# Projection epilogue moved from ScalarE and Pool to VectorE: bias pre-added to the residual tile, synchronisation rewired, low-weight matmuls widened to 128 rows

A Trainium2 kernel in raw Bass, reviewed for correctness before it was run.

## The reference

~~~python
import numpy as np
import jax
import jax.numpy as jnp
def _softmax(x, axis=-1):
    return jax.nn.softmax(x, axis=axis)
def _gelu(x):
    return jax.nn.gelu(x, approximate=True)
def _silu(x):
    return jax.nn.silu(x)
def _sigmoid(x):
    return jax.nn.sigmoid(x)
def _layernorm(x, axis=-1, eps=1e-05):
    m = jnp.mean(x, axis=axis, keepdims=True)
    v = jnp.var(x, axis=axis, keepdims=True)
    return (x - m) / jnp.sqrt(v + eps)
def _scatter_add(tgt, idx, src, axis=0):
    return tgt.at[idx].add(src)
def _segment_sum(src, seg, n):
    return jax.ops.segment_sum(src, seg, n)
kernel_name = 'mk_conv_preact_d1_conv_nchw384_r2_6287c4'
def setup_inputs(seed: int=0):
    np.random.seed(seed)
    _w = jnp.asarray
    def _rec_inputs():
        import jax
        import jax.numpy as jnp
        _gk = jax.random.key(seed)
        x = -0.0001538 + 1 * jax.random.normal(jax.random.fold_in(_gk, 1), (16, 192, 32, 32), jnp.float32)
        return x
    x = _rec_inputs()
    def _L0_conv_setup():
        import jax, jax.numpy as jnp
        import numpy as np
        DIM = 192
        DIM_HEAD = 32
        NUM_HEAD = DIM // DIM_HEAD
        SCALE = DIM_HEAD ** (-0.5)
        key = jax.random.key(seed)
        k1, k2, k3, k4 = jax.random.split(key, 4)
        x = jax.random.normal(k1, (16, DIM, 32, 32), dtype=jnp.float32)
        qkv_w = jax.random.normal(k2, (3 * DIM, DIM), dtype=jnp.float32) * DIM ** (-0.5)
        proj_w = jax.random.normal(k3, (DIM, DIM), dtype=jnp.float32) * DIM ** (-0.5)
        proj_b = jax.random.normal(k4, (DIM,), dtype=jnp.float32) * 0.01
        return {'x': x, 'qkv_w': qkv_w, 'proj_w': proj_w, 'proj_b': proj_b}
    _L0_conv_all = _L0_conv_setup()
    _L0_conv_in = {k: v for k, v in _L0_conv_all.items() if k in ('qkv_w', 'proj_w', 'proj_b')}
    del _L0_conv_all
    return {'x': x, 'L0_conv_qkv_w': _L0_conv_in['qkv_w'], 'L0_conv_proj_w': _L0_conv_in['proj_w'], 'L0_conv_proj_b': _L0_conv_in['proj_b']}
def reference(x, L0_conv_qkv_w, L0_conv_proj_w, L0_conv_proj_b):
    import jax
    import jax.numpy as jnp
    def _L0_conv_ref(x, qkv_w, proj_w, proj_b):
        import jax, jax.numpy as jnp
        import numpy as np
        DIM = 192
        DIM_HEAD = 32
        NUM_HEAD = DIM // DIM_HEAD
        SCALE = DIM_HEAD ** (-0.5)
        B, C, H, W = x.shape
        N = H * W
        xt = x.reshape(B, C, N).transpose(0, 2, 1)
        qkv = jnp.einsum('bnc,oc->bno', xt, qkv_w)
        qkv = qkv.reshape(B, N, 3, NUM_HEAD, DIM_HEAD).transpose(2, 0, 3, 1, 4)
        q, k, v = (qkv[0], qkv[1], qkv[2])
        attn = jnp.einsum('bhnd,bhmd->bhnm', q, k) * SCALE
        attn = jax.nn.softmax(attn, axis=-1)
        out = jnp.einsum('bhnm,bhmd->bhnd', attn, v)
        out = out.transpose(0, 2, 1, 3).reshape(B, N, C)
        out = jnp.einsum('bnc,oc->bno', out, proj_w) + proj_b
        return out.transpose(0, 2, 1).reshape(B, C, H, W)
    def _gn(v, G=32, eps=1e-05):
        B_, C_, H_, W_ = v.shape
        g = v.reshape(B_, G, C_ // G, H_, W_)
        m = jnp.mean(g, axis=(2, 3, 4), keepdims=True)
        s = jnp.var(g, axis=(2, 3, 4), keepdims=True)
        return ((g - m) / jnp.sqrt(s + eps)).reshape(v.shape)
    def _ln_c(v, eps=1e-06):
        m = jnp.mean(v, axis=1, keepdims=True)
        s = jnp.var(v, axis=1, keepdims=True)
        return (v - m) / jnp.sqrt(s + eps)
    def _ln_t(v, eps=1e-05):
        m = jnp.mean(v, axis=-1, keepdims=True)
        s = jnp.var(v, axis=-1, keepdims=True)
        return (v - m) / jnp.sqrt(s + eps)
    def _to_tokens(v):
        B_, C_, H_, W_ = v.shape
        return v.reshape(B_, C_, H_ * W_).transpose(0, 2, 1)
    def _from_tokens(t, like):
        B_, C_, H_, W_ = like.shape
        return t.transpose(0, 2, 1).reshape(B_, C_, H_, W_)
    x = x + _L0_conv_ref(_gn(x), L0_conv_qkv_w, L0_conv_proj_w, L0_conv_proj_b)
    return x
_drawn_inputs = setup_inputs
def setup_inputs(seed=0):
    import zlib
    import numpy as np
    out = dict(_drawn_inputs(seed))
    spreads = {}
    factors = {'L0_conv_proj_b': 6.007}
    for name, (base, spread) in spreads.items():
        noise = np.random.default_rng([zlib.crc32(name.encode()), seed]).standard_normal(out[name].shape)
        drawn = base * np.exp(spread * noise) if base else spread * noise
        out[name] = jnp.asarray(drawn.astype(out[name].dtype))
    for name, factor in factors.items():
        out[name] = (out[name] * factor).astype(out[name].dtype)
    return out
~~~

## The kernel before

This version passed the check below.

Parts that the change does not touch are left out, as marked.

~~~python
from contextlib import ExitStack
from math import sqrt
import numpy as np
import concourse.bass as bass
from concourse import mybir
F32 = mybir.dt.float32
F16 = mybir.dt.float16
ALU = mybir.AluOpType
ACT = mybir.ActivationFunctionType
AX_X = mybir.AxisListType.X
BATCH = 16
C = 192
H = W = 32
N = H * W
HEADS = 6
D = C // HEADS
GROUPS = 32
GROUP = C // GROUPS
EPS = 1e-5
SCALE = D ** -0.5
P = 128
HALF = 512
HALVES = N // HALF
TILES = N // P
PAIRS = HEADS // 2
SLOTS = PAIRS * TILES
CB = C - P
SCORE_UNITS = 4
SCORE_BANKS = 2
MAX_BANKS = 3
MAX_UNITS = SCORE_UNITS * SLOTS // MAX_BANKS
RING = 4
PAIR_RING = 4
OM = C // 2
STACK = 3 * D
SHIFTED = STACK + 2
SHIFT = 2.0 ** 15
LIMIT = 8192.0
XHAT_MAX = sqrt(GROUP * N)
PROJ_LIMIT = 64.0
LEAD = 12
SHIFT_SLOTS = {5: 1, 13: 2, 21: 0}
STATS_AT = ((16, 1), (16, 3), (17, 1), (17, 3))
AGGREGATE_AT = (20, 2)
MEAN_SLOT, VAR_SLOT = 0, 2
XHAT_AT = ((3, 3), (4, 1), (5, 3), (6, 1), (6, 3), (7, 3), (9, 1), (9, 3))
XLO_SLOTS = (8, 10)
QK_FIRST_SLOTS = (12, 13, 14, 15, 16, 17)
QK_SECOND_SLOTS = (17, 19, 22)
V_SECOND_SLOTS = (14, 15, 18, 20)
V_SLOTS = (7, 8, 11, 14)
QK_SLOTS = (12, 16, 19)
QK_LATE_SLOTS = (3, 4, 6)
PROJ_SLOTS = (17, 18, 20, 22)
EXTRA_SLOTS = (*SHIFT_SLOTS, MEAN_SLOT, VAR_SLOT, *V_SLOTS, *QK_SLOTS, *QK_LATE_SLOTS, *PROJ_SLOTS)
assert len(set(EXTRA_SLOTS)) == len(EXTRA_SLOTS)
STACK_SLOTS = {7: 0, 9: 1, 11: 2}
LOAD_SLOT = 10
PAIR = 2
PAIR_COUNTED = PAIR + 3
PAIRS_A_HEAD = TILES // PAIR
HEADS_TAKEN = TILES
SUMS_TAKEN = TILES + 4
SUMS_SPREAD = TILES + 5
INVERTED = TILES + 6
INV_SPREAD = TILES + 7
DIVIDED = TILES + 11
MOVED = (23, 22, 22)
COUNT_UNIT, HEADS_UNIT, SUMS_UNIT = 3, 2, 3
STATS = 9
XHAT = 8
LO = 2
MOVE = 16
ATTN_MOVES = 4
STACK_MOVES = 6
class Step:
# ... lines 77 to 108 left out
    def made(self, i):
        return (self.b + 2, self.parity) if i < len(self.qk_slots) else (self.b + 1, 1 - self.parity)
    def ordinal(self, slot):
        return self.extras + sum(self.extra(s) is not None for s in range(slot))
    def due(self, s, offset, every):
# ... lines 114 to 121 left out
SPREAD = 4 * HALF // P
SETUP = 19
LOOP_FIRST, LOOP_END = 1, 13
# ... lines 125 to 141 left out
def group_norm_attention(nc, x, qkv_wT, proj_wT, proj_b, group_mean, identity, out):
    with ExitStack() as ctx:
        def sb(name, shape, dt):
            return ctx.enter_context(nc.sbuf_tensor(name, shape, dt))
        def psum(name, shape):
            return ctx.enter_context(nc.psum_tensor(name, shape, F32))
        def sem(name):
            return ctx.enter_context(nc.semaphore(name))
# ... lines 150 to 167 left out
        sums_sb = sb("sums_sb", [P, HALF], F32)
        sums_spread = sb("sums_spread", [P, SPREAD], F32)
        inv_spread = sb("inv_spread", [P, SPREAD], F32)
        inv_rows = nc.dram_tensor("inv_rows", (4, HALF), F32, kind="Internal").ap()
        inv_sb = sb("inv_sb", [P, HALF], F32)
        heads_out = sb("heads_out", [P, HALF], F32)
        heads_hi = sb("heads_hi", [P, HALF], F16)
        heads_lo = sb("heads_lo", [P, HALF], F16)
        attn_a_hi = sb("attn_a_hi", [P, N], F16)
        attn_a_lo = sb("attn_a_lo", [P, N], F16)
        attn_b = sb("attn_b", [P, N], F16)
        x_res = sb("x_res", [OM, 2, N], F32)
        projected = sb("projected", [OM, 2, HALF], F32)
        w_f32 = prob_pairs[:, 0, 0:2, 0:3 * C]
        wp_f32 = prob_pairs[:, 0, 2:4, 0:C]
        w_abs = prob_pairs[:, 1, 0:2, 0:3 * C]
        wp_abs = prob_pairs[:, 1, 2:4, 0:C]
        w_hi = sb("w_hi", [P, 2, 3 * C], F16)
        w_lo = sb("w_lo", [P, 2, 3 * C], F16)
        wp_hi = sb("wp_hi", [P, 2, C], F16)
        wp_lo = sb("wp_lo", [P, 2, C], F16)
        bias = sb("bias", [OM, 2], F32)
        mean_a = sb("mean_a", [P, 2, P], F32)
        mean_b = sb("mean_b", [CB, 2, P], F32)
        ident = sb("ident", [P, P], F32)
# ... lines 193 to 232 left out
        pairs_added = sem("pairs_added")
        heads_done = sem("heads_done")
        sums_done = sem("sums_done")
        heads_taken = sem("heads_taken")
        sums_taken = sem("sums_taken")
        sums_spread_out = sem("sums_spread_out")
        inverted = sem("inverted")
        inv_gathered = sem("inv_gathered")
        inv_broadcast = sem("inv_broadcast")
        divided = sem("divided")
        heads_hi_ready = sem("heads_hi_ready")
        heads_lo_ready = sem("heads_lo_ready")
        proj_taken = sem("proj_taken")
        residual_added = sem("residual_added")
        attn_moved = sem("attn_moved")
        res_loaded = sem("res_loaded")
        y_stored = sem("y_stored")
        block = ctx.enter_context(nc.Block())
        @block.sync
        def _(sp):
            sp.dma_start(w_f32[:, 0, :], qkv_wT[0:P, :]).then_inc(const_loaded, MOVE)
            for r in range(2):
                sp.dma_start(w_f32[CB * r:CB * (r + 1), 1, :], qkv_wT[P:C, :]).then_inc(const_loaded, MOVE)
            sp.dma_start(wp_f32[:, 0, :], proj_wT[0:P, :]).then_inc(const_loaded, MOVE)
            for r in range(2):
                sp.dma_start(wp_f32[CB * r:CB * (r + 1), 1, :], proj_wT[P:C, :]).then_inc(const_loaded, MOVE)
            sp.dma_start(bias[:, :], proj_b).then_inc(const_loaded, MOVE)
            sp.dma_start(ident[:, :], identity).then_inc(const_loaded, MOVE)
            sp.dma_start(mean_a[:, 0, :], group_mean[0:P, 0:P]).then_inc(const_loaded, MOVE)
            sp.dma_start(mean_b[:, 0, :], group_mean[P:C, 0:P]).then_inc(const_loaded, MOVE)
            for r in range(2):
                to = slice(CB * r, CB * (r + 1))
                sp.dma_start(mean_a[:, 1, to], group_mean[0:P, P:C]).then_inc(const_loaded, MOVE)
                sp.dma_start(mean_b[:, 1, to], group_mean[P:C, P:C]).then_inc(const_loaded, MOVE)
            def load_x(j):
                sp.dma_start(x_sb[:, 0, :], x[j, 0:P, :]).then_inc(x_loaded, MOVE)
                for r in range(2):
                    sp.dma_start(x_sb[CB * r:CB * (r + 1), 1, :], x[j, P:C, :]).then_inc(x_loaded, MOVE)
            load_x(0)
            sp.sem_inc(y_stored, MOVE)
# ... lines 273 to 278 left out
            def step(st):
                b = st.b
                for s in range(SLOTS):
                    if s == QK_FIRST_SLOTS[-1] + 1 and not st.follow and st.project_in:
                        sp.wait_ge(extra_freed, st.ordinal(s))
                        for p in range(PAIRS):
                            stack_pair(st.parity, p)
                    if s in STACK_SLOTS and st.late:
                        sp.wait_ge(extra_freed, st.ordinal(QK_LATE_SLOTS[-1]) + 1)
                        stack_pair(1 - st.parity, STACK_SLOTS[s])
                    if s > 0 and st.extra(s - 1) is not None and st.extra(s - 1)[0] == "shift":
# ... lines 290 to 298 left out
                        sp.dma_start(sums_spread[:, :], sums_sb[0:P:D, :]
                                     ).then_inc(sums_spread_out, MOVE)
                    for j, par, p in st.due(s, INV_SPREAD, TILES):
                        k = PAIRS * j + p
                        sp.wait_ge(inverted, k + 1)
                        sp.dma_start(inv_rows[:, :].rearrange("g (q n) -> (g q) n", n=SPREAD),
                                     inv_spread[:, :]).then_inc(inv_gathered, MOVE)
                        sp.wait_ge(inv_gathered, MOVE * (k + 1))
                        sp.dma_start(inv_sb[:, :], inv_rows[:, :].unsqueeze(1).broadcast_to([4, D, HALF])
                                     ).then_inc(inv_broadcast, MOVE)
                    for j, par, p in st.moved(s):
                        if p == 0 and st.tail:
                            sp.wait_ge(residual_added, 4 * b)
                        else:
                            sp.wait_ge(heads_lo_ready, PAIRS * j + p + 1)
                        for half in range(HALVES):
                            n, rows = slice(HALF * half, HALF * (half + 1)), slice(2 * D * half, 2 * D * (half + 1))
                            for lo, (to, row) in enumerate((((attn_a_hi, 0), (attn_a_lo, 0)),
                                                            ((attn_a_hi, 2 * D), (attn_a_lo, 2 * D)),
                                                            ((attn_b, 0), (attn_b, 2 * D)))[p]):
                                sp.dma_start(to[row:row + 2 * D, n],
                                             (heads_hi, heads_lo)[lo][rows, :]).then_inc(attn_moved, MOVE)
                    if s == 4 and st.tail:
                        sp.wait_ge(y_stored, MOVE * b)
                        sp.dma_start(x_res[:, :, :],
                                     x[b - 1, :, :].rearrange("(t p) n -> p t n", p=OM)).then_inc(res_loaded, MOVE)
                    if s == LOAD_SLOT and st.project_in and not (isinstance(b, int) and b + 3 >= BATCH):
                        sp.wait_ge(xhat_ready, XHAT * (b + 3))
                        load_x(b + 3)
                    if s == SLOTS - 1 and st.tail:
                        sp.wait_ge(residual_added, 4 * b)
                        sp.dma_start(out[b - 1, :, :].rearrange("(t p) n -> p t n", p=OM),
                                     x_res[:, :, :]).then_inc(y_stored, MOVE)
            run_steps(sp, step)
            sp.wait_ge(y_stored, MOVE * (BATCH + 1))
        @block.tensor
        def _(pe):
            pe.wait_ge(setup, 5)
            for i in range(4):
                ps = extra_ps[:, 0:C] if i == 3 else (scores_ps[:, i, 0:C] if i < 2 else max_ps[:, 0, 0:C])
                w = (wp_abs[:, :, :] if i == 3 else w_abs[:, :, C * i:C * (i + 1)])
                pe.matmul(ps, ones[:, :], w[:, 0, :], start=True, stop=False)
                last = pe.matmul(ps, ones[0:CB, :], w[0:CB, 1, :], start=False, stop=True)
            last.then_inc(l1_ready, 1)
            def row_max(st, s, u):
# ... lines 344 to 353 left out
                pe.matmul(max_ps[:, bank, :], q_stack[0:STACK, par, h, P * tile:P * (tile + 1)],
                          k_stack[0:STACK, par, h, HALF * half:HALF * (half + 1)],
                          start=True, stop=True).then_inc(max_filled[bank], 1)
            def fill(st, s, part):
                kind, i = st.extra(s)
                g = st.ordinal(s)
                if part == 0 and due(g):
                    pe.wait_ge(extra_freed, g)
                last = None
                if kind == "shift" and part == 0:
                    pe.wait_ge(neg_max_ready, PAIRS * st.shifted(i)[0] + i + 1)
                    last = pe.transpose(extra_ps[0:2 * TILES, 0:P], neg_max[:, :], ident[:, :])
                elif kind in ("mean", "var") and part == 0:
                    pe.wait_ge(stats_step, STATS * (st.b + 2) + (6 if kind == "mean" else 9))
                    for t in range(2):
                        per_chan = (chan_stats[:, 0, 0:1], chan_stats[0:CB, 1, 0:1]) if kind == "mean" else \
# ... lines 370 to 377 left out
                        pe.wait_ge(xlo_ready, LO * (j + 1))
                    o, n = slice(P * t, P * (t + 1)), slice(HALF * half, HALF * (half + 1))
                    last = product(part, extra_ps[:, :], w_hi[:, :, o], w_lo[:, :, o], xhat_a_hi[:, par, n],
                                   xhat_a_lo[:, par, n], xhat_b[:, par, n])
                elif kind == "v":
                    par, o = 1 - st.parity, slice(2 * C, 3 * C)
                    n = slice(P * (2 * i + part), P * (2 * i + part + 1))
                    to = extra_ps[:, C * part:C * (part + 1)]
                    pe.matmul(to, xhat_a_hi[:, par, n], w_hi[:, 0, o], start=True, stop=False)
                    pe.matmul(to, xhat_a_hi[:, par, n], w_lo[:, 0, o], start=False, stop=False)
                    pe.matmul(to, xhat_a_lo[:, par, n], w_hi[:, 0, o], start=False, stop=False)
                    pe.matmul(to, xhat_b[:, par, n], w_hi[:, 1, o], start=False, stop=False)
                    second = pe.matmul(to, xhat_b[0:CB, par, n], w_lo[0:CB, 1, o], start=False, stop=True)
                    last = second if part == 1 else None
                elif kind == "proj":
                    t, half = divmod(i, 2)
                    if i == 0 and part == 0:
                        pe.wait_ge(attn_moved, MOVE * ATTN_MOVES * PAIRS * st.b)
                    o, n = slice(OM * t, OM * (t + 1)), slice(HALF * half, HALF * (half + 1))
                    last = product(part, extra_ps[0:OM, :], wp_hi[:, :, o], wp_lo[:, :, o], attn_a_hi[:, n],
                                   attn_a_lo[:, n], attn_b[:, n])
                if last is not None:
                    last.then_inc(extra_filled, 1)
            def product(part, to, hi, lo, a_hi, a_lo, b):
                if part == 0:
                    pe.matmul(to, hi[:, 0, :], a_hi, start=True, stop=False)
                    pe.matmul(to, lo[:, 0, :], a_hi, start=False, stop=False)
                    pe.matmul(to, hi[:, 0, :], a_lo, start=False, stop=False)
                    return None
                pe.matmul(to, hi[:, 1, :], b, start=False, stop=False)
                return pe.matmul(to, lo[0:CB, 1, :], b[0:CB, :], start=False, stop=True)
            def score(st, s, u):
                p, tile = divmod(s, TILES)
                a, half = divmod(u, 2)
                h, g = 2 * p + a, SCORE_UNITS * (SLOTS * st.b + s) + u
                if tile == 0 and u == 0:
                    pe.wait_ge(shift_moved, MOVE * 2 * (PAIRS * st.b + p + 1))
                if due(g - SCORE_BANKS + 1):
                    pe.wait_ge(probs_ready, g - SCORE_BANKS + 1)
                pe.matmul(scores_ps[:, u_bank(s, u), :],
                          k_stack[0:SHIFTED, st.parity, h, P * tile:P * (tile + 1)],
                          q_stack[0:SHIFTED, st.parity, h, HALF * half:HALF * (half + 1)],
                          start=True, stop=True).then_inc(scores_ready, 1)
            def weigh(b, par, s):
                p, tile = divmod(s, TILES)
# ... lines 423 to 447 left out
            def step(st):
                for s in range(SLOTS):
                    for u in range(SCORE_UNITS):
# ... lines 451 to 457 left out
                        if u >= 2 and st.extra(s) is not None:
                            fill(st, s, u - 2)
                        if u == COUNT_UNIT:
                            for j, par, q in st.due(s, PAIR_COUNTED, PAIR):
                                count(j, q)
                        if st.maxed(s) is not None:
                            row_max(st, s, u)
            run_steps(pe, step)
        @block.scalar
        def _(act):
            def take(st, s):
                kind, i = s > 0 and st.extra(s - 1) or (None, 0)
                if kind in ("qk", "v", "proj"):
                    g = st.ordinal(s - 1)
                    act.wait_ge(extra_filled, g + 1)
                if kind == "qk":
                    t, half = divmod(i, 2)
                    if i == 0 and due(st.b + 2):
                        for p in range(PAIRS):
                            act.wait_ge(stacked[p], MOVE * STACK_MOVES * (st.b + 2))
                    nc.scalar.copy(qk_hi[:, t, HALF * half:HALF * (half + 1)],
                                   extra_ps[:, :]).then_inc(qk_hi_ready, 1)
                elif kind == "v":
                    nc.scalar.copy(v_sb[:, 1 - st.parity, 2 * i:2 * i + 2, :].rearrange("p t c -> p (t c)"),
                                   extra_ps[:, 0:2 * C]).then_inc(extra_freed, 1)
                elif kind == "proj":
                    if i >= 2:
                        act.wait_ge(residual_added, 4 * (st.b - 1) + i - 1)
                    elif i == 0:
                        act.wait_ge(res_loaded, MOVE * st.b)
                    nc.scalar.activation(projected[:, i % 2, :], extra_ps[0:OM, :], ACT.Identity,
                                         bias=bias[:, i // 2:i // 2 + 1], scale=proj_unscale[0:OM, 0:1]
                                         ).then_inc(extra_freed, 1)
            def split_heads(st, s):
                for j, par, p in st.due(s, DIVIDED + 1, TILES):
                    k = PAIRS * j + p
                    act.wait_ge(divided, k + 1)
                    if due(k):
                        act.wait_ge(attn_moved, MOVE * ATTN_MOVES * k)
                    nc.scalar.copy(heads_hi[:, :], heads_out[:, :]).then_inc(heads_hi_ready, 1)
            def normalise(st, k):
                t, hi, half = k // 4, k // 2 % 2, k % 2
                if k == 0:
                    act.wait_ge(rstd_step, 2 * (st.b + 3))
                    if due(st.b + 2):
                        act.wait_ge(xlo_ready, LO * (st.b + 2))
                n = slice(HALF * half, HALF * (half + 1))
                to = (xhat[:, t, n], (xhat_a_hi, xhat_b)[t][:, st.parity, n])[hi]
                nc.scalar.activation(to, x_sb[:, t, n], ACT.Identity, bias=neg_mu_rstd[:, t:t + 1],
                                     scale=rstd[:, t:t + 1]).then_inc(xhat_ready, 1)
            def copy_heads(st, s):
                for j, par, p in st.due(s, HEADS_TAKEN, TILES):
                    k = PAIRS * j + p
                    act.wait_ge(heads_done, TILES * (k + 1))
                    if due(k - 1):
                        act.wait_ge(divided, k - 1)
                    nc.scalar.copy(heads_sb[:, (par + p) % 2, :], heads_ps[:, :]).then_inc(heads_taken, 1)
            def copy_sums(st, s):
                for j, par, p in st.due(s, SUMS_TAKEN, TILES):
                    k = PAIRS * j + p
                    act.wait_ge(sums_done, PAIRS_A_HEAD * (k + 1))
                    if due(k):
                        act.wait_ge(sums_spread_out, MOVE * k)
                    nc.scalar.copy(sums_sb[:, :], sums_ps[:, :]).then_inc(sums_taken, 1)
            def between(st, s, u):
# ... lines 523 to 530 left out
            def step(st):
                for s in range(SLOTS):
                    take(st, s)
                    if st.attend:
                        for u in range(SCORE_UNITS):
                            a, half = divmod(u, 2)
                            g = SCORE_UNITS * (SLOTS * st.b + s) + u
                            if u == 0 and due(SLOTS * st.b + s - RING + 1):
                                act.wait_ge(heads_done, SLOTS * st.b + s - RING + 1)
                                act.wait_ge(pairs_added, 2 * (SLOTS // 2 * st.b + (s - RING) // 2 + 1))
                            act.wait_ge(scores_ready, g + 1)
                            nc.scalar.activation(probs[:, a, s % RING, HALF * half:HALF * (half + 1)],
                                                 scores_ps[:, u_bank(s, u), :], ACT.Exp,
                                                 scale=exp_scale[:, 0:1]).then_inc(probs_ready, 1)
                            between(st, s, u)
                    else:
# ... lines 547 to 550 left out
        def _(pool):
            nc.gpsimd.memset(k_stack[STACK:SHIFTED, :, :, :], SHIFT).then_inc(shift_set, 1)
            def step(st):
                for s in range(SLOTS):
                    if st.project_in and s == VAR_SLOT:
                        pool.wait_ge(extra_freed, st.ordinal(s) + 1)
                        nc.gpsimd.tensor_tensor(rstd[:, :], var_eps[:, :], minus_half[:, :],
                                                ALU.pow).then_inc(rstd_step, 1)
                        pool.wait_ge(rstd_step, 2 * (st.b + 2) + 1)
                        nc.gpsimd.tensor_tensor(neg_mu_rstd[:, :], neg_mu[:, :], rstd[:, :],
                                                ALU.mult).then_inc(rstd_step, 1)
                    if st.project_in and s == XLO_SLOTS[0]:
                        pool.wait_ge(xhat_ready, XHAT * (st.b + 2) + XHAT // 2)
                        nc.gpsimd.tensor_tensor(xhat_a_lo[:, st.parity, :], xhat[:, 0, :],
                                                xhat_a_hi[:, st.parity, :], ALU.subtract).then_inc(xlo_ready, 1)
                    if st.project_in and s == XLO_SLOTS[1]:
                        pool.wait_ge(xhat_ready, XHAT * (st.b + 3))
                        if st.attend:
                            pool.wait_ge(pairs_added, 2 * (SLOTS // 2 * st.b + s // 2))
                        else:
                            pool.wait_ge(xlo_ready, 2 * (st.b + 2) + 1)
                        nc.gpsimd.tensor_tensor(xhat_b[CB:P, st.parity, :], xhat[CB:P, 1, :],
                                                xhat_b[CB:P, st.parity, :], ALU.subtract).then_inc(xlo_ready, 1)
                        pool.wait_ge(xlo_ready, 2 * (st.b + 3))
                    for j, par, p in st.due(s, DIVIDED, TILES):
                        k = PAIRS * j + p
                        pool.wait_ge(inv_broadcast, MOVE * (k + 1))
                        if due(k):
                            pool.wait_ge(heads_lo_ready, k)
                        nc.gpsimd.tensor_tensor(heads_out[:, :], heads_sb[:, (par + p) % 2, :], inv_sb[:, :],
                                                ALU.mult).then_inc(divided, 1)
                    for j, par, p in st.due(s, DIVIDED + 2, TILES):
                        k = PAIRS * j + p
                        pool.wait_ge(heads_hi_ready, k + 1)
                        nc.gpsimd.tensor_tensor(heads_lo[:, :], heads_out[:, :], heads_hi[:, :],
                                                ALU.subtract).then_inc(heads_lo_ready, 1)
                    if st.tail and s - 1 in PROJ_SLOTS:
                        i = PROJ_SLOTS.index(s - 1)
                        t, half = divmod(i, 2)
                        pool.wait_ge(extra_freed, st.ordinal(s - 1) + 1)
                        if i == 0:
                            pool.wait_ge(res_loaded, MOVE * st.b)
                        n = slice(HALF * half, HALF * (half + 1))
                        nc.gpsimd.tensor_tensor(x_res[:, t, n], projected[:, i % 2, :], x_res[:, t, n],
                                                ALU.add).then_inc(residual_added, 1)
                    if st.attend and s % 2 == 1:
                        j = s // 2
                        for a in range(2):
                            pool.wait_ge(probs_ready, SCORE_UNITS * (SLOTS * st.b + s) + 2 * (a + 1))
                            counted = SLOTS // PAIR * st.b + j - PAIR_RING + 1
                            if a == 0 and due(counted):
                                pool.wait_ge(sums_done, counted)
                            nc.gpsimd.tensor_tensor(prob_pairs[:, a, j % PAIR_RING, :],
                                                    probs[:, a, (s - 1) % RING, :],
                                                    probs[:, a, s % RING, :], ALU.add).then_inc(pairs_added, 1)
            run_steps(pool, step)
        @block.vector
        def _(dve):
            nc.vector.memset(minus_half[:, :], -0.5)
            nc.vector.memset(ones[:, :], 1.0).then_inc(setup, 1)
            dve.wait_ge(const_loaded, MOVE * 14)
            for t in range(2):
                for w, absolute in ((w_f32, w_abs), (wp_f32, wp_abs)):
                    nc.vector.scalar_tensor_tensor(out=absolute[:, t, :], in0=w[:, t, :], scalar=-1.0,
                                                   in1=w[:, t, :], op0=ALU.mult,
                                                   op1=ALU.max).then_inc(setup, 1)
            dve.wait_ge(l1_ready, 1)
            nc.vector.tensor_reduce(l1_max[:, 0:2], scores_ps[:, 0:2, 0:C], AX_X, ALU.max).then_inc(setup, 1)
            nc.vector.tensor_reduce(l1_max[:, 2:3], max_ps[:, 0, 0:C], AX_X, ALU.max).then_inc(setup, 1)
            nc.vector.tensor_reduce(l1_max[:, 3:4], extra_ps[:, 0:C], AX_X, ALU.max).then_inc(setup, 1)
            dve.wait_ge(setup, 8)
            nc.vector.tensor_scalar(unscale[:, 0:3], l1_max[:, 0:3], XHAT_MAX / LIMIT, 1e-30,
                                    ALU.mult, ALU.max).then_inc(setup, 1)
            nc.vector.tensor_scalar(unscale[:, 3:4], l1_max[:, 3:4], 1.0 / PROJ_LIMIT, 1e-30,
                                    ALU.mult, ALU.max).then_inc(setup, 1)
            dve.wait_ge(setup, 10)
            nc.vector.reciprocal(rescale[:, :], unscale[:, :]).then_inc(setup, 1)
            nc.vector.tensor_scalar(exp_scale[:, :], unscale[:, 0:1], unscale[:, 1:2], SCALE,
                                    ALU.mult, ALU.mult)
            nc.vector.tensor_scalar(proj_unscale[:, :], unscale[:, 2:3], unscale[:, 3:4], None, ALU.mult)
            dve.wait_ge(setup, 11)
            for i in range(3):
                sec = slice(C * i, C * (i + 1))
                nc.vector.tensor_scalar(w_f32[:, :, sec], w_f32[:, :, sec], rescale[:, i:i + 1], None,
                                        ALU.mult).then_inc(setup, 1)
            nc.vector.tensor_scalar(wp_f32[:, :, :], wp_f32[:, :, :], rescale[:, 3:4], None,
                                    ALU.mult).then_inc(setup, 1)
            dve.wait_ge(setup, 15)
            nc.vector.tensor_copy(w_hi[:, :, :], w_f32[:, :, :]).then_inc(setup, 1)
            nc.vector.tensor_copy(wp_hi[:, :, :], wp_f32[:, :, :]).then_inc(setup, 1)
            dve.wait_ge(setup, 17)
            nc.vector.tensor_tensor(w_lo[:, :, :], w_f32[:, :, :], w_hi[:, :, :], ALU.subtract).then_inc(setup, 1)
            nc.vector.tensor_tensor(wp_lo[:, :, :], wp_f32[:, :, :], wp_hi[:, :, :],
                                    ALU.subtract).then_inc(setup, 1)
            def half_statistics(st, n):
                t, half = divmod(n, 2)
                if n == 0:
                    dve.wait_ge(x_loaded, MOVE * 3 * (st.b + 4))
                nc.vector.bn_stats(half_stats[:, t, half, :],
                                   x_sb[:, t, HALF * half:HALF * (half + 1)]).then_inc(stats_step, 1)
            def statistics(st):
                dve.wait_ge(stats_step, STATS * (st.b + 3) + 4)
                dve.sem_inc(halves_seen, 1)
                for t in range(2):
                    nc.vector.bn_aggr(chan_stats[:, t, :],
                                      half_stats[:, t, :, :].rearrange("p a b -> p (a b)")).then_inc(stats_step, 1)
            def row_max(st, s, u):
# ... lines 658 to 661 left out
                turn, bank = divmod(SCORE_UNITS * s + u, MAX_BANKS)
                dve.wait_ge(max_filled[bank], MAX_UNITS * j + turn + 1)
                if tile == 0 and u == 0 and due(k):
                    dve.wait_ge(neg_max_ready, k)
                nc.vector.tensor_reduce(half_max[:, a, tile, half:half + 1], max_ps[:, bank, :], AX_X,
                                        ALU.max).then_inc(max_read[bank], 1)
            def read(st, s):
                kind, i = st.extra(s)
                g = st.ordinal(s)
                if kind == "shift":
                    k = PAIRS * st.shifted(i)[0] + i
                    dve.wait_ge(extra_filled, g + 1)
                    if due(k):
                        dve.wait_ge(shift_moved, MOVE * 2 * k)
                    turned = extra_ps[0:2 * TILES, 0:P]
                    nc.vector.tensor_scalar(shift_rows[:, 0, :], turned, 1.0 / SHIFT, None,
                                            ALU.mult).then_inc(shift_step, 1)
                    dve.wait_ge(shift_step, 2 * k + 1)
                    nc.vector.scalar_tensor_tensor(out=shift_rows[:, 1, :], in0=turned, scalar=1.0 / SHIFT,
                                                   in1=shift_rows[:, 0, :], op0=ALU.mult,
                                                   op1=ALU.subtract).then_inc(shift_step, 1)
                    dve.wait_ge(shift_step, 2 * k + 2)
                    dve.sem_inc(extra_freed, 1)
                elif kind == "mean":
                    j = st.b + 2
                    dve.wait_ge(extra_filled, g + 1)
                    nc.vector.tensor_tensor(mu_off[:, :], chan_stats[:, :, 0], extra_ps[:, 0:2],
                                            ALU.subtract).then_inc(stats_step, 1)
                    nc.vector.tensor_scalar(neg_mu[:, :], extra_ps[:, 0:2], -1.0, None,
                                            ALU.mult).then_inc(extra_freed, 1)
                    dve.wait_ge(stats_step, STATS * j + 7)
                    nc.vector.tensor_tensor(mu_off2[:, :], mu_off[:, :], mu_off[:, :],
                                            ALU.mult).then_inc(stats_step, 1)
                    dve.wait_ge(stats_step, STATS * j + 8)
                    nc.vector.tensor_tensor(chan_var[:, :], chan_stats[:, :, 1], mu_off2[:, :],
                                            ALU.add).then_inc(stats_step, 1)
                elif kind == "var":
                    dve.wait_ge(extra_filled, g + 1)
                    nc.vector.tensor_scalar(var_eps[:, :], extra_ps[:, 0:2], EPS, None,
                                            ALU.add).then_inc(extra_freed, 1)
                elif kind == "qk":
                    t, half = divmod(i, 2)
                    n = slice(HALF * half, HALF * (half + 1))
                    dve.wait_ge(qk_hi_ready, 6 * st.made(i)[0] + i + 1)
                    nc.vector.tensor_tensor(qk_lo[:, t, n], extra_ps[:, :], qk_hi[:, t, n],
                                            ALU.subtract).then_inc(extra_freed, 1)
            def step(st):
                for s in range(SLOTS):
                    for u in range(SCORE_UNITS):
                        if u == 0 and s > 0 and st.extra(s - 1) is not None:
                            read(st, s - 1)
                        if st.take_stats and (s, u) in STATS_AT:
                            half_statistics(st, STATS_AT.index((s, u)))
# ... lines 715 to 718 left out
                    for j, par, p in st.due(s, INVERTED, TILES):
                        k = PAIRS * j + p
                        dve.wait_ge(sums_spread_out, MOVE * (k + 1))
                        if due(k):
                            dve.wait_ge(inv_gathered, MOVE * k)
                        nc.vector.reciprocal(inv_spread[:, :], sums_spread[:, :]).then_inc(inverted, 1)
                    if st.maxed(s) is not None and st.maxed(s)[2] % TILES == TILES - 1:
                        j, par, at = st.maxed(s)
                        for bank in range(MAX_BANKS):
                            dve.wait_ge(max_read[bank], MAX_UNITS * j
                                        + (SCORE_UNITS * (at + 1) - bank + MAX_BANKS - 1) // MAX_BANKS)
                        nc.vector.tensor_reduce(neg_max[:, :],
                                                half_max[:, :, :, :].rearrange("p a t h -> p (a t) h"),
                                                AX_X, ALU.max, negate=True).then_inc(neg_max_ready, 1)
            run_steps(dve, step)
def u_bank(s, u):
    return (SCORE_UNITS * s + u) % SCORE_BANKS
def kernel(x, L0_conv_qkv_w, L0_conv_proj_w, L0_conv_proj_b):
# ... lines 737 to 750 left out
    ins = [nc.dram_tensor(name, a.shape, mybir.dt.from_np(a.dtype), kind="ExternalInput").ap()
           for name, a in arrays.items()]
    out = nc.dram_tensor("out", (BATCH, C, N), F32, kind="ExternalOutput").ap()
# ... lines 754 to 757 left out
~~~

## The change

The projection used to be drained from PSUM by ScalarE into `projected`, then added to the residual by Pool, with a `residual_added` handshake between them. Now Pool adds the bias into `x_res` once per image at `BIAS_SLOT`, and VectorE finishes each projection tile with one fused multiply-add straight from `extra_ps` into `x_res`. This removes a staging buffer and two semaphores and takes work off ScalarE, while `extra_freed` signals that the projection is done. The second-block low-weight matmuls now use all 128 rows, so the lo×lo term is included as well.

~~~diff
--- before.py
+++ after.py
@@ -58,8 +58,9 @@
 LOAD_SLOT = 10
 PAIR = 2
 PAIR_COUNTED = PAIR + 3
 PAIRS_A_HEAD = TILES // PAIR
+BIAS_SLOT = 9
 HEADS_TAKEN = TILES
 SUMS_TAKEN = TILES + 4
 SUMS_SPREAD = TILES + 5
 INVERTED = TILES + 6
@@ -176,9 +177,8 @@
         attn_a_hi = sb("attn_a_hi", [P, N], F16)
         attn_a_lo = sb("attn_a_lo", [P, N], F16)
         attn_b = sb("attn_b", [P, N], F16)
         x_res = sb("x_res", [OM, 2, N], F32)
-        projected = sb("projected", [OM, 2, HALF], F32)
         w_f32 = prob_pairs[:, 0, 0:2, 0:3 * C]
         wp_f32 = prob_pairs[:, 0, 2:4, 0:C]
         w_abs = prob_pairs[:, 1, 0:2, 0:3 * C]
         wp_abs = prob_pairs[:, 1, 2:4, 0:C]
@@ -241,10 +241,9 @@
         inv_broadcast = sem("inv_broadcast")
         divided = sem("divided")
         heads_hi_ready = sem("heads_hi_ready")
         heads_lo_ready = sem("heads_lo_ready")
-        proj_taken = sem("proj_taken")
-        residual_added = sem("residual_added")
+        res_biased = sem("res_biased")
         attn_moved = sem("attn_moved")
         res_loaded = sem("res_loaded")
         y_stored = sem("y_stored")
         block = ctx.enter_context(nc.Block())
@@ -307,9 +306,9 @@
                         sp.dma_start(inv_sb[:, :], inv_rows[:, :].unsqueeze(1).broadcast_to([4, D, HALF])
                                      ).then_inc(inv_broadcast, MOVE)
                     for j, par, p in st.moved(s):
                         if p == 0 and st.tail:
-                            sp.wait_ge(residual_added, 4 * b)
+                            sp.wait_ge(extra_freed, st.ordinal(PROJ_SLOTS[-1]) + 1)
                         else:
                             sp.wait_ge(heads_lo_ready, PAIRS * j + p + 1)
                         for half in range(HALVES):
                             n, rows = slice(HALF * half, HALF * (half + 1)), slice(2 * D * half, 2 * D * (half + 1))
@@ -325,9 +324,9 @@
                     if s == LOAD_SLOT and st.project_in and not (isinstance(b, int) and b + 3 >= BATCH):
                         sp.wait_ge(xhat_ready, XHAT * (b + 3))
                         load_x(b + 3)
                     if s == SLOTS - 1 and st.tail:
-                        sp.wait_ge(residual_added, 4 * b)
+                        sp.wait_ge(extra_freed, st.ordinal(PROJ_SLOTS[-1]) + 1)
                         sp.dma_start(out[b - 1, :, :].rearrange("(t p) n -> p t n", p=OM),
                                      x_res[:, :, :]).then_inc(y_stored, MOVE)
             run_steps(sp, step)
             sp.wait_ge(y_stored, MOVE * (BATCH + 1))
@@ -386,9 +385,9 @@
                     pe.matmul(to, xhat_a_hi[:, par, n], w_hi[:, 0, o], start=True, stop=False)
                     pe.matmul(to, xhat_a_hi[:, par, n], w_lo[:, 0, o], start=False, stop=False)
                     pe.matmul(to, xhat_a_lo[:, par, n], w_hi[:, 0, o], start=False, stop=False)
                     pe.matmul(to, xhat_b[:, par, n], w_hi[:, 1, o], start=False, stop=False)
-                    second = pe.matmul(to, xhat_b[0:CB, par, n], w_lo[0:CB, 1, o], start=False, stop=True)
+                    second = pe.matmul(to, xhat_b[:, par, n], w_lo[:, 1, o], start=False, stop=True)
                     last = second if part == 1 else None
                 elif kind == "proj":
                     t, half = divmod(i, 2)
                     if i == 0 and part == 0:
@@ -404,9 +403,9 @@
                     pe.matmul(to, lo[:, 0, :], a_hi, start=False, stop=False)
                     pe.matmul(to, hi[:, 0, :], a_lo, start=False, stop=False)
                     return None
                 pe.matmul(to, hi[:, 1, :], b, start=False, stop=False)
-                return pe.matmul(to, lo[0:CB, 1, :], b[0:CB, :], start=False, stop=True)
+                return pe.matmul(to, lo[:, 1, :], b, start=False, stop=True)
             def score(st, s, u):
                 p, tile = divmod(s, TILES)
                 a, half = divmod(u, 2)
                 h, g = 2 * p + a, SCORE_UNITS * (SLOTS * st.b + s) + u
@@ -466,9 +465,9 @@
         @block.scalar
         def _(act):
             def take(st, s):
                 kind, i = s > 0 and st.extra(s - 1) or (None, 0)
-                if kind in ("qk", "v", "proj"):
+                if kind in ("qk", "v"):
                     g = st.ordinal(s - 1)
                     act.wait_ge(extra_filled, g + 1)
                 if kind == "qk":
                     t, half = divmod(i, 2)
@@ -479,16 +478,8 @@
                                    extra_ps[:, :]).then_inc(qk_hi_ready, 1)
                 elif kind == "v":
                     nc.scalar.copy(v_sb[:, 1 - st.parity, 2 * i:2 * i + 2, :].rearrange("p t c -> p (t c)"),
                                    extra_ps[:, 0:2 * C]).then_inc(extra_freed, 1)
-                elif kind == "proj":
-                    if i >= 2:
-                        act.wait_ge(residual_added, 4 * (st.b - 1) + i - 1)
-                    elif i == 0:
-                        act.wait_ge(res_loaded, MOVE * st.b)
-                    nc.scalar.activation(projected[:, i % 2, :], extra_ps[0:OM, :], ACT.Identity,
-                                         bias=bias[:, i // 2:i // 2 + 1], scale=proj_unscale[0:OM, 0:1]
-                                         ).then_inc(extra_freed, 1)
             def split_heads(st, s):
                 for j, par, p in st.due(s, DIVIDED + 1, TILES):
                     k = PAIRS * j + p
                     act.wait_ge(divided, k + 1)
@@ -583,17 +574,13 @@
                         k = PAIRS * j + p
                         pool.wait_ge(heads_hi_ready, k + 1)
                         nc.gpsimd.tensor_tensor(heads_lo[:, :], heads_out[:, :], heads_hi[:, :],
                                                 ALU.subtract).then_inc(heads_lo_ready, 1)
-                    if st.tail and s - 1 in PROJ_SLOTS:
-                        i = PROJ_SLOTS.index(s - 1)
-                        t, half = divmod(i, 2)
-                        pool.wait_ge(extra_freed, st.ordinal(s - 1) + 1)
-                        if i == 0:
-                            pool.wait_ge(res_loaded, MOVE * st.b)
-                        n = slice(HALF * half, HALF * (half + 1))
-                        nc.gpsimd.tensor_tensor(x_res[:, t, n], projected[:, i % 2, :], x_res[:, t, n],
-                                                ALU.add).then_inc(residual_added, 1)
+                    if st.tail and s == BIAS_SLOT:
+                        pool.wait_ge(res_loaded, MOVE * st.b)
+                        for t in range(2):
+                            nc.gpsimd.tensor_scalar(x_res[:, t, :], x_res[:, t, :], bias[:, t:t + 1], None,
+                                                    ALU.add).then_inc(res_biased, 1)
                     if st.attend and s % 2 == 1:
                         j = s // 2
                         for a in range(2):
                             pool.wait_ge(probs_ready, SCORE_UNITS * (SLOTS * st.b + s) + 2 * (a + 1))
@@ -698,8 +685,17 @@
                 elif kind == "var":
                     dve.wait_ge(extra_filled, g + 1)
                     nc.vector.tensor_scalar(var_eps[:, :], extra_ps[:, 0:2], EPS, None,
                                             ALU.add).then_inc(extra_freed, 1)
+                elif kind == "proj":
+                    t, half = divmod(i, 2)
+                    n = slice(HALF * half, HALF * (half + 1))
+                    if i == 0:
+                        dve.wait_ge(res_biased, 2 * st.b)
+                    dve.wait_ge(extra_filled, g + 1)
+                    nc.vector.scalar_tensor_tensor(out=x_res[:, t, n], in0=extra_ps[0:OM, :],
+                                                   scalar=proj_unscale[0:OM, 0:1], in1=x_res[:, t, n],
+                                                   op0=ALU.mult, op1=ALU.add).then_inc(extra_freed, 1)
                 elif kind == "qk":
                     t, half = divmod(i, 2)
                     n = slice(HALF * half, HALF * (half + 1))
                     dve.wait_ge(qk_hi_ready, 6 * st.made(i)[0] + i + 1)
~~~

## The check

The check is the build for the chip, then a run in the instruction-level simulator with its race detector on. The run must end, and the outputs must be finite and agree with the reference within bounds. The ways it can end:

A. it passes
B. a data race: two accesses to the same memory (SBUF, PSUM or DRAM) that nothing orders, a PSUM bank conflict among them
C. a semaphore race: a wait that different increments can meet, or an increment or clear that is not ordered with a wait and can change what the wait sees
D. deadlock or hang: instructions wait on each other for ever, whether the build finds the cycle, the simulator stops, or the run times out
E. NaN or inf turns up in an output or on the way
F. wrong values: finite, but they differ from the reference by more than the check allows
G. a read of memory that was never written or still holds another tile's data, or an access out of bounds
H. the build refuses the kernel: no space, an operand or instruction that the hardware rules do not allow, or a check of the builder such as low-precision accumulation
I. the chip stops the program with an error

## The review, before the run

**Least trusted: the move of pair 0 in a tail step.** In SP, `if p == 0 and st.tail:` now waits only on `extra_freed >= st.ordinal(PROJ_SLOTS[-1]) + 1`. The DMAs that follow overwrite `attn_a_*` and read `heads_hi` and `heads_lo`.

- Overwriting `attn_a_*` is covered. VectorE frees proj 3 only after PE has finished reading the attention tiles.
- Reading `heads_lo` needs Pool's subtract for the same pair. It is due at `DIVIDED + 2` = 8+11+2 = slot 21, and the move is at slot 23. The other branch waits for it explicitly (`heads_lo_ready`).
- The old wait, `residual_added >= 4*b`, was met by Pool's own add at slot 23. That add follows the slot-21 subtract in Pool's program order, so it covered `heads_lo` implicitly. The new semaphore is raised by VectorE.

**Can Pool's slot 21 reach SP another way?**

- VectorE's proj 3 read waits on `extra_filled` from PE slot 22. Its only direct Pool wait here is `res_biased`, from slot 9.
- PE at slot 22 waits on `probs_ready`, so on ScalarE at slot 22 at most. ScalarE there waits for `pairs_added` up to `(22-4)//2 + 1` = 10 pairs, which is Pool slot 19. The pair made at slot 21 is first required by ScalarE at the next step's slot 0.
- PE's `count` at slot 21 takes pair 8, made at Pool slot 17.
- SP's slot-23 reciprocal work waits on `inverted` and `inv_gathered`, which come from VectorE and DMA.
- `heads_hi` is covered: ScalarE writes it around slot 20, before the slot-22 exponentials that PE waits for.

Pool may therefore have completed slot 19 and still owe the slot-21 subtract when SP issues the move. Nothing orders the Pool write of `heads_lo` before the DMA read. This holds for each step from b=1 to 15 that both attends and has a tail. At b=0 the explicit wait is taken. The omitted PE and SP lines could hide an edge, but the slot arithmetic gives none.

**`x_res`.** SP loads it at slot 4 after `y_stored >= MOVE*b`. Pool adds the bias at slot 9 after `res_loaded >= MOVE*b`. VectorE waits `res_biased >= 2*st.b`, and Pool raises it twice per tail step, so counts match from b=1. The four VectorE updates hit disjoint `(t, half)` regions. The store waits for all four through `extra_freed`. Safe.

**`extra_ps` and `extra_freed`.** There is still one increment per proj, now from VectorE. Proj slots 17, 18, 20, 22 are read at 18, 19, 21, 23, inside the step. PE waits `extra_freed >= g` before each fill, so increments from different engines are serial. No semaphore race.

**Deadlock.** Pool's bias add at slot 9 waits only for SP's slot-4 load. VectorE at slot 18 needs Pool slot 9 and PE slot 17. No cycle.

**Operands.** `scalar_tensor_tensor` has one PSUM input, `extra_ps[0:OM, :]`, and one SBUF tensor. The Trainium skill's PSUM page allows VectorE at most one PSUM tensor input. All operands start at partition 0. Pool's `tensor_scalar` touches SBUF only.

**Constants.** `proj_unscale` precedes the setup increments covered by `dve.wait_ge(setup, 15)`. `bias` is among the 14 constant loads VectorE waits for, and Pool is already downstream of VectorE.

**Widened matmuls.** `w_lo` and `wp_lo` are computed over all 128 rows, and the second block is loaded twice. Rows `CB:P` of `xhat_b` and `attn_b` hold the low parts and were already read by the `hi` matmul. The change adds lo×lo, with no unwritten memory and slightly better accuracy.

**Numerics.** `x + bias` followed by the scaled product is only a reordering of fp32 sums. A stale `heads_lo` would perturb only a low-order fp16 part, so values might survive; the race detector is the likelier objector.

A 0.14, B 0.78, C 0.02, D 0.02, E 0.005, F 0.015, G 0.005, H 0.01, I 0.005.

Forecast: B

## The result

The version failed with a data race.

~~~text
RaceCondition: Single-core race (core 0)
READ(heads_lo) without proper synchronization with prior op WRITE(heads_lo) which is Pool instruction #77, but this READ is only synchronized with Pool instructions through #76. The current op is SDMA packets on HWDGE queue of SP (qSPDynamicHW) engines 0,1,2,3,4,5,6,7,8,9,10,11,12,13,14,15 (#126 on engine 0).
Prior Instruction I-8640 :  PL TensorTensor wait:S[heads_hi_ready]>=R[Pool_tmp_8617] out=[dt.float16@heads_lo_set:[[512, 128], [1, 512]]] in=[dt.float32@heads_out_set:[[512, 128], [1, 512]], dt.float16@heads_hi_set:[[512, 128], [1, 512]]] op=AluOpType.subtract  update:S[heads_lo_ready]++1
Current Instruction I-282 :  SP DMACopy out=[dt.float16@attn_a_lo_set:[[1024, 64], [1, 512]]] in=[dt.float16@heads_lo_set:[[512, 64], [1, 512]]] queue=qSPDynamicHW mode=Copy oob_is_err=True cce_op=AluOpType.bypass single_packet=False ant_dge_precooked=False  update:S[attn_moved]+=16
~~~

## The repair

A later version passed the same check. Against the failing version:

~~~diff
--- before.py
+++ after.py
@@ -236,18 +236,19 @@
         heads_taken = sem("heads_taken")
         sums_taken = sem("sums_taken")
         sums_spread_out = sem("sums_spread_out")
         inverted = sem("inverted")
         inv_gathered = sem("inv_gathered")
         inv_broadcast = sem("inv_broadcast")
         divided = sem("divided")
         heads_hi_ready = sem("heads_hi_ready")
         heads_lo_ready = sem("heads_lo_ready")
+        res_seen = sem("res_seen")
         res_biased = sem("res_biased")
         attn_moved = sem("attn_moved")
         res_loaded = sem("res_loaded")
         y_stored = sem("y_stored")
         block = ctx.enter_context(nc.Block())
         @block.sync
         def _(sp):
             sp.dma_start(w_f32[:, 0, :], qkv_wT[0:P, :]).then_inc(const_loaded, MOVE)
             for r in range(2):
@@ -302,20 +303,19 @@
                         sp.wait_ge(inverted, k + 1)
                         sp.dma_start(inv_rows[:, :].rearrange("g (q n) -> (g q) n", n=SPREAD),
                                      inv_spread[:, :]).then_inc(inv_gathered, MOVE)
                         sp.wait_ge(inv_gathered, MOVE * (k + 1))
                         sp.dma_start(inv_sb[:, :], inv_rows[:, :].unsqueeze(1).broadcast_to([4, D, HALF])
                                      ).then_inc(inv_broadcast, MOVE)
                     for j, par, p in st.moved(s):
                         if p == 0 and st.tail:
                             sp.wait_ge(extra_freed, st.ordinal(PROJ_SLOTS[-1]) + 1)
-                        else:
-                            sp.wait_ge(heads_lo_ready, PAIRS * j + p + 1)
+                        sp.wait_ge(heads_lo_ready, PAIRS * j + p + 1)
                         for half in range(HALVES):
                             n, rows = slice(HALF * half, HALF * (half + 1)), slice(2 * D * half, 2 * D * (half + 1))
                             for lo, (to, row) in enumerate((((attn_a_hi, 0), (attn_a_lo, 0)),
                                                             ((attn_a_hi, 2 * D), (attn_a_lo, 2 * D)),
                                                             ((attn_b, 0), (attn_b, 2 * D)))[p]):
                                 sp.dma_start(to[row:row + 2 * D, n],
                                              (heads_hi, heads_lo)[lo][rows, :]).then_inc(attn_moved, MOVE)
                     if s == 4 and st.tail:
                         sp.wait_ge(y_stored, MOVE * b)
@@ -571,18 +571,19 @@
                         nc.gpsimd.tensor_tensor(heads_out[:, :], heads_sb[:, (par + p) % 2, :], inv_sb[:, :],
                                                 ALU.mult).then_inc(divided, 1)
                     for j, par, p in st.due(s, DIVIDED + 2, TILES):
                         k = PAIRS * j + p
                         pool.wait_ge(heads_hi_ready, k + 1)
                         nc.gpsimd.tensor_tensor(heads_lo[:, :], heads_out[:, :], heads_hi[:, :],
                                                 ALU.subtract).then_inc(heads_lo_ready, 1)
                     if st.tail and s == BIAS_SLOT:
                         pool.wait_ge(res_loaded, MOVE * st.b)
+                        pool.sem_inc(res_seen, 1)
                         for t in range(2):
                             nc.gpsimd.tensor_scalar(x_res[:, t, :], x_res[:, t, :], bias[:, t:t + 1], None,
                                                     ALU.add).then_inc(res_biased, 1)
                     if st.attend and s % 2 == 1:
                         j = s // 2
                         for a in range(2):
                             pool.wait_ge(probs_ready, SCORE_UNITS * (SLOTS * st.b + s) + 2 * (a + 1))
                             counted = SLOTS // PAIR * st.b + j - PAIR_RING + 1
                             if a == 0 and due(counted):
~~~

## Which parts matter

Each of these was run through the same check:

- only the part of the repair at lines 245 to 245 (from `res_biased = sem("res_biased")`) of the failing version: failed with a data race, as before
- only the part of the repair at lines 311 to 312 (from `else:`) of the failing version: passed the check

## Why

**The fault.** In SP's move of the heads, the branch for pair 0 of a tail step lost the ordering it had been getting indirectly:

`if p == 0 and st.tail:`
`sp.wait_ge(extra_freed, st.ordinal(PROJ_SLOTS[-1]) + 1)`
`else:`
`sp.wait_ge(heads_lo_ready, PAIRS * j + p + 1)`

The DMAs below it read `heads_hi` and `heads_lo`. Pool writes `heads_lo` at offset `DIVIDED + 2` = 8 + 11 + 2 = 21, and pair 0 moves at `MOVED[0]` = 23. For p = 0 of a tail step the explicit wait on `heads_lo_ready` sits in the `else` and is skipped.

**Why the old branch was safe.** It waited on `residual_added >= 4*b`. Pool itself raised the last of those increments at slot 23 (`s - 1 in PROJ_SLOTS`, with 22 the last entry). That is after the slot-21 subtract in Pool's own order, so the wait covered `heads_lo` without naming it.

The change moved the projection's last operation to VectorE, and `extra_freed` is now raised there. That still protects `attn_a_hi` and `attn_a_lo`, because VectorE waits for PE's last projection matmul. It says nothing about Pool's slot 21.

**How far the new edge reaches into Pool.**
- VectorE's read of projection tile 3 waits for `extra_filled`, which PE raises.
- PE's scores wait for `probs_ready`, raised by ScalarE.
- ScalarE at slot 22 waits for `pairs_added >= 2*(12b + (22 - 4)//2 + 1)` = 2*(12b + 10). That is pairs 0 to 9 of the step, and pair 9 is made at Pool slot 19. Slot 23 gives the same number.

In Pool's order, the tensor operation just before the slot-21 subtract is the second pair add of slot 19, since slot 20 has none. The edge therefore stops exactly one instruction short. This agrees with the tool: the write is "Pool instruction #77", and the read is "only synchronized with Pool instructions through #76". The message also names the subtract (heads_out and heads_hi in, heads_lo out) and the SP copy from `heads_lo` to `attn_a_lo`.

**What repairs it.** Removing `else:` makes the `heads_lo_ready` wait unconditional. For k = 3b the wait is for 3b + 1, and Pool raises the semaphore once per pair, so it is met exactly when that pair's subtract completes. Pool's subtract itself waits on `heads_hi_ready`, so `heads_hi` is covered as well. This cures the fault: the reader now waits for its producer. The `extra_freed` wait stays, and must, because it protects the overwritten `attn_a_*` tiles. The run with only lines 311 to 312 changed passed.

**What has nothing to do with it.** The declaration of `res_seen`, run alone, failed as before. `pool.sem_inc(res_seen, 1)` was not in the passing partial run, and no printed line waits on that semaphore. Neither is needed for this check.

The passing partial run also keeps the rest of the change: the bias add on Pool, the fused VectorE update and the 128-row low-weight matmuls. None of them fails this check.

**Not settled.** The evidence does not show what `res_seen` is for, or whether the values in the failing version would have been wrong.

## On a chip

It could do harm: if Pool lags, SP's DMA could copy an earlier pair's `heads_lo` beside the current `heads_hi`, which spoils the low-order part of the attention output; no chip run is shown, and the schedule puts the move two slots after the subtract. The hazard rests on the code and on the Trainium skill's "Trainium Architecture — The Big Picture", which states that engines run independently and that unsynchronised access to the same memory is a real hazard.

## The review in hindsight

The review was right in letter, buffer, writer and reader. The deciding step was to ask what else the deleted wait had been ordering: "That add follows the slot-21 subtract in Pool's program order, so it covered `heads_lo` implicitly. The new semaphore is raised by VectorE."

It then did not stop at suspicion. It followed the new semaphore back through VectorE, PE and ScalarE, and found that the chain reaches only "10 pairs, which is Pool slot 19". The tool's "#76" against "#77" is the same statement.

It also separated the two hazards of the move. Overwriting `attn_a_*` is covered by `extra_freed`, and reading `heads_lo` is not. The repair keeps the first wait and adds the second.

Its closing of the other suspicions is borne out by the run in which only lines 311 to 312 changed. Its remark that the widened matmuls are slightly more accurate is not measured by any run shown.

## What to carry to other kernels

When an operation moves from one engine to another, list everything that its old semaphore ordered, including earlier instructions of the old engine that were covered only by program order. For each buffer that the waiter reads, trace the new semaphore back to that buffer's writer and count how far the chain reaches; here it fell one Pool instruction short. When a wait has an `if`/`else` that picks between two semaphores, check whether both hazards exist in the same branch, because one may protect the destination and the other the source.
